# A change to a kernel

A Trainium2 kernel in raw Bass. Each change is traced through the code before it is run; then its result is given, and at the end why.

## The inputs

From the reference program:

~~~python
kernel_name = 'mk_gnn_resnorm_d2_gnn_r8_d2e7c8'
~~~

The reference program's inputs, by name, type and shape:

~~~text
x: float32 [6250, 64]
src: int32 [206250]
dst: int32 [206250]
edge_attr_64: float32 [206250, 64]
L0_gnn_W_l1: float32 [64, 128]
L0_gnn_b_l1: float32 [128]
L0_gnn_W_r1: float32 [64, 128]
L0_gnn_W_l2: float32 [128, 128]
L0_gnn_b_l2: float32 [128]
L0_gnn_W_r2: float32 [128, 128]
L0_gnn_W_out: float32 [128, 64]
L0_gnn_b_out: float32 [64]
L1_gnn_u: float32 [256, 64]
L1_gnn_W1a: float32 [128, 64]
L1_gnn_b1a: float32 [64]
L1_gnn_W1b: float32 [64, 64]
L1_gnn_b1b: float32 [64]
L1_gnn_W2a: float32 [192, 64]
L1_gnn_b2a: float32 [64]
L1_gnn_W2b: float32 [64, 64]
L1_gnn_b2b: float32 [64]
~~~

## The kernel

This version passes the check below. Parts that the changes do not touch are left out, as marked.

~~~python
from contextlib import ExitStack
import math
import concourse.bass as bass
from concourse import mybir
F32 = mybir.dt.float32
BF16 = mybir.dt.bfloat16
FP16 = mybir.dt.float16
I32 = mybir.dt.int32
I16 = mybir.dt.int16
ALU = mybir.AluOpType
ACT = mybir.ActivationFunctionType
AX_X = mybir.AxisListType.X
# ... lines 13 to 15 left out
F = 64
H = 128
EPS = 1e-5
ALPHA = 1.6732632423543772848170429916717
SCALE = 1.0507009873554804934193349852946
# ... lines 21 to 23 left out
GROUP = 8
PAIR = 2
SUB = GROUP // PAIR
# ... lines 27 to 33 left out
SB_GROUPS = 56
SBN = SB_GROUPS * GROUP
NSB = 14
PAIRS = NSB // 2
BODIES = 7
BG = SB_GROUPS // BODIES
BH = SRC_BLOCKS // BODIES
SLOTS = 16
AT_ONCE = 4
CH = 112
# ... lines 44 to 46 left out
NCH = SBN // CH
# ... lines 48 to 50 left out
NEG = -(-E // EG)
ETAIL = E - (NEG - 1) * EG
WIN = 64
RING = 3
DEEP = 6
RG = 7
NR = 6
PG = RG * NR
NEGC = NEG - PG
CELL = 2 * P
NCELL = -(-N // CELL)
PWIN = 256
UT = 4
# ... lines 64 to 77 left out
NTILES = len(TILE_CELL)
UNITS = NTILES // UT
UNIT_RANGE = [r for r, tiles in enumerate(CELL_TILES) for _ in range(sum(tiles) // UT)]
STEPS = UNITS + 3
# ... lines 82 to 84 left out
SLOT_STEPS = [[k for k in range(STEPS) if step_slot(k) == h] for h in range(NEGC)]
# ... lines 86 to 106 left out
def build(nc, x, src, dst, edge_attr, Wl1, bl1, Wr1, Wl2, bl2, Wr2, Wout, bout,
# ... lines 108 to 118 left out
    with ExitStack() as ctx:
        def sb(name, shape, dt):
            return ctx.enter_context(nc.sbuf_tensor(name, shape, dt))
# ... lines 122 to 165 left out
        ident = sb("ident", [P, P], F32)
        zrow = sb("zrow", [P, 512], BF16)
        aggS = sb("aggS", [P, 2, SBN], F32)
        agg3S = sb("agg3S", [F + 1, 2, SBN], F32)
# ... lines 170 to 175 left out
        inv_c = sb("inv_c", [CH, NCH], F32)
        inv = sb("inv", [CH, NSB, NCH], F32)
# ... lines 178 to 180 left out
        hs = sb("hs", [CH, NCH, H], F32)
        ht = sb("ht", [CH, NCH, H], F32)
        hv = sb("hv", [CH, NCH, H], F32)
        hpart = sb("hpart", [CH, 3, NCH, H], BF16)
        Wl2s, Wr2s = sb("Wl2s", [H, H], F32), sb("Wr2s", [H, H], F32)
        Wouts = sb("Wouts", [H, F], F32)
# ... lines 187 to 193 stand in the diff
        shift_b = sb("shift_b", [F, CH], F32)
        WbT = sb("WbT", [F, F + 1], F32)
# ... lines 196 to 218 left out
        at = [0]
# ... lines 220 to 238 left out
        msg_p = [edge_buf(UT * (F + 1)).rearrange("p (j f) -> p j f", j=UT) for _ in range(2)]
# ... lines 240 to 251 left out
        iota_p = edge_buf1(PWIN)
# ... lines 253 to 271 left out
        before, ones16 = sb("before", [P, P], FP16), sb("ones16", [P, P], FP16)
# ... lines 273 to 276 left out
        h1m = [ar1[0:CH, hw + i * NCH * H:hw + (i + 1) * NCH * H].rearrange("p (c f) -> p c f", f=H) for i in range(2)]
        g2S = aggS[:, 0, :]
        h2T = aggS[:, 1, :]
        x2T = agg3S[0:F, 0, :]
        hTs = xTs
        yv = sb("yv", [CH, NCH, F], F32)
        yd = sb("yd", [CH, NCH, F], F32)
        x2c = ar1[0:CH, hw + 2 * NCH * H:hw + 2 * NCH * H + NCH * F].rearrange("p (c f) -> p c f", f=F)
        pc = iota_i[0:CH, 0:NCH * F].bitcast(F32).rearrange("p (c f) -> p c f", f=F)
        st = sb("st", [CH, 4, NCH], F32)
        hr = iota_i[0:CH, :].bitcast(F32).rearrange("p (c f) -> p c f", f=H)
# ... lines 288 to 294 stand in the diff
        cnt_ps = [bank(f"cnt_ps{i}", [P, 512]) for i in range(2)]
        agg_ps = bank("agg_ps", [P, 512])
        agg3_ps = bank("agg3_ps", [P, 512])
        u_ps = bank("u_ps", [P, 512])
        v_ps = bank("v_ps", [P, 512])
        t_ps = bank("t_ps", [P, 512])
        t2_ps = bank("t2_ps", [P, 512])
        pads_set = sem("pads_set")
# ... lines 303 to 328 left out
        hx_in = [sem("hx_in0"), sem("hx_in1")]
        (agg2_ready, agg2_moved, hT_turned, hT_moved, u2_ready, v2_ready, h2_ready, h2_turned, h2_moved, o_ready,
         var_ready, std_ready, x2_ready, x2_kept, x2_turned, x2_moved, pq_ready, p_ready, p_stored, dve2) = (
            sem(n) for n in ("agg2_ready", "agg2_moved", "hT_turned", "hT_moved", "u2_ready", "v2_ready", "h2_ready",
# ... lines 333 to 343 left out
        drel_made, acc_zero, ones_set = sem("drel_made"), sem("acc_zero"), sem("ones_set")
        wt_turned, wt_moved, wts_ready, wts_made = sem("wt_turned"), sem("wt_moved"), sem("wts_ready"), sem("wts_made")
# ... lines 346 to 362 left out
        pm_dst_in, PM_DST_IN = firsts_in, 16
        p_back, P_BACK = part_in[2], 16
        p_split, P_SPLIT = parts_in, 48
        unit_in, UNIT_IN = [rows_ready, win_turned, rel_ready], [NSB, NSB, (SETS + 1) * NSB]
        unit_turned, UNIT_TURNED = win_moved, 2 * NSB
        unit_moved, UNIT_MOVED = hot_ready, NSB * SB_GROUPS
        lanes_spread, LANES_SPREAD = h_relu, NSB
        lanes_hot, LANES_HOT = win_dve, 2 * SETS * NSB
# ... lines 371 to 387 left out
        def general_begins(eng):
            eng.wait_ge(p_stored, 16 * NSB)
            eng.wait_ge(x2_kept, NSB)
# ... lines 391 to 393 left out
        def general_ends(eng):
            eng.wait_ge(p_stored, 2 * 16 * NSB)
            eng.wait_ge(x2_kept, 2 * NSB)
            eng.wait_ge(x2_moved, 2 * NSB)
            eng.wait_ge(pq_ready, 2 * NSB)
        def edges_end(eng):
            eng.wait_ge(acc_added, ADDS)
            eng.wait_ge(seg_ready, NEGC)
            eng.wait_ge(selu_act, 2 * NEGC)
            eng.wait_ge(unit_selu, UNIT_SELU + 2 * UNITS)
        @block.sync
        def _(sp):
            sp.wait_ge(pads_set, 1)
            sp.dma_start(dst_i[0:full, :], dst[0:full * EPP].rearrange("(p j) -> p j", j=EPP)).then_inc(dst_in, 16)
            sp.dma_start(dst_i[full:full + 1, 0:tail], dst[full * EPP:E].rearrange("(p j) -> p j", p=1)).then_inc(dst_in, 16)
            sp.wait_ge(pads_set, 2)
# ... lines 410 to 412 left out
            sp.wait_ge(pads_set, 3)
# ... lines 414 to 426 left out
            sp.wait_ge(lane_moved, 1)
# ... lines 428 to 434 stand in the diff
                sp.dma_start(to if isinstance(to, bass.AP) else to[:, :], frm).then_inc(w2_in, 16)
            sp.wait_ge(pads_set, 4)
# ... lines 437 to 443 left out
            def superblock(s, half):
# ... lines 445 to 449 left out
                sp.dma_start(A_d[bass.ds(s, 1), :, :].rearrange("a p n -> (a p) n"), A_sb[:, half, :]).then_inc(A_stored[half], 16)
# ... lines 451 to 455 left out
            for r, tiles in enumerate(CELL_TILES):
                n, top = sum(tiles), sum(sum(t) for t in CELL_TILES[:r])
                sp.dma_start(sorted_d[top * P:(top + n) * P, :].rearrange("(p t) f -> p (t f)", p=P).rearrange("p (t f) -> p t f", f=2 * (F + 2)),
                             zrow[:, 0:4 * (F + 2)].bitcast(F32).unsqueeze(1).to_broadcast([P, n // 2, 2 * (F + 2)])).then_inc(pm_blank, 16)
            with nc.allow_non_contiguous_dma(reason="the first destination of every range"):
                sp.dma_start(pm_dst[:, :], dst[0:PG * EG].rearrange("(r q) -> r q", q=RG * EG)[:, 0].partition_broadcast(P)).then_inc(pm_dst_in, 16)
# ... lines 462 to 483 left out
            def load_hx(m, half):
                at = NSB - 2 if isinstance(m, int) and m == 0 else m - 2
# ... lines 486 to 615 left out
        def _(pool):
# ... lines 617 to 689 left out
            for r, tiles in enumerate(CELL_TILES):
                top = sum(sum(t) for t in CELL_TILES[:r])
                for b, e in cell_runs(tiles):
                    pool.iota(pm_first[:, r, b:e], [[(tiles + [1])[b], e - b]], top + sum(tiles[:b]), 0,
                              allow_small_or_imprecise_dtypes=True).then_inc(pm_const, 1)
# ... lines 695 to 703 left out
            pool.memset(src_e[:, NEG - 1, :], 0).then_inc(pads_set, 1)
            pool.memset(dst_e[:, NEG - 1, :], NO_NODE).then_inc(pads_set, 1)
# ... lines 706 to 726 left out
                pool.memset(sumT, 0.0).then_inc(g_set, 1)
                general_ends(pool)
# ... lines 729 to 739 stand in the diff
                for j in range(EJ):
                    pool.indirect_dma_start(
                        out=gath[k][:, j * F:(j + 1) * F], out_offset=None, in_=p_d,
                        in_offset=bass.IndirectOffsetOnAxis(ap=src_cur[k][:, j:j + 1], axis=0)).then_inc(gath_in[k], 16)
# ... lines 744 to 746 left out
                pool.sem_inc(pool_at, 1)
                gather(g, k)
# ... lines 749 to 754 stand in the diff
            for g in range(NEGC // DEEP * DEEP, NEGC):
                gather_next(g, g % DEEP)
            pool.wait_ge(flagB, 1)
            left = pool.value_load(flag_i[0:1, 1:2], min_val=0, max_val=1)
            with pool.If_ne(pool.to_reg(left), 0):
                edges_end(pool)
                pool.memset(acc[:, :], 0.0).then_inc(ge_zero, 1)
                def general_gather(g):
                    pool.wait_ge(ge_idx, g + 1)
                    pool.sem_inc(pool_at, 1)
                    for j in range(EJ):
                        pool.indirect_dma_start(
                            out=gath[0][:, j * F:(j + 1) * F], out_offset=None, in_=p_d,
                            in_offset=bass.IndirectOffsetOnAxis(ap=src_cur[0][:, j:j + 1], axis=0)).then_inc(ge_rows, 16)
# ... lines 769 to 775 left out
        def _(act):
            act.wait_ge(iota_set, 9)
            act.activation(iota_code[:, :, :], iota_i[:, 0:P].unsqueeze(2).to_broadcast([P, P, 2]), ACT.Copy, bias=1.0).then_inc(consts, 1)
            act.activation(iota_w[:, :], iota_i[:, 0:WIN], ACT.Copy).then_inc(consts, 1)
            act.wait_ge(lane_made, 1)
            act.activation(comb[:, :, 0:ROW], lane_i.rearrange("p (r c) -> p r c", c=ROW), ACT.Copy).then_inc(lane_moved, 1)
            act.wait_ge(x_in, 32)
            act.activation(X12[:, :, 0:F], x_rows.rearrange("p (b f) -> p b f", f=F), ACT.Copy).then_inc(x1_made, 1)
# ... lines 784 to 838 left out
            act.activation(WbT[:, 0:F], t_ps[0:F, 0:F], ACT.Copy, scale=SCALE).then_inc(wt_moved, 1)
            def load_group(q):
                if q >= PG:
# ... lines 842 to 844 left out
                    act.wait_ge(pm_gone[k], 16 * EJ * (q // PRING))
                act.dma_start(pm_row[:, k, :, 0:F], edge_attr[q * EG:(q + 1) * EG, :].rearrange("(p j) f -> p j f", j=EJ)).then_inc(pm_in[k], 16)
# ... lines 847 to 854 stand in the diff
                act.activation(h2T, t2_ps[:, 0:SBN], ACT.Copy).then_inc(h2_moved, 1)
                if s is not None:
                    load_group(3 * s + 3)
                act.wait_ge(var_ready, m + 1)
                act.activation(st[:, 3, :], st[:, 2, :], ACT.Sqrt, bias=eps_t[0:CH, 0:1], scale=1.0 / F).then_inc(std_ready, 1)
# ... lines 860 to 865 stand in the diff
            def move_agg2(s):
                act.wait_ge(agg2_ready, s + 1)
                act.activation(g2S, agg_ps[:, 0:SBN], ACT.Copy).then_inc(agg2_moved, 1)
# ... lines 869 to 877 left out
            with act.If_ne(act.to_reg(left), 0):
                general_begins(act)
                act.wait_ge(sums_done, 1)
                with act.Fori(0, NSB) as m:
                    act.wait_ge(h_ready, m + NSB)
                    act.sem_inc(act_at, 1)
                    act.activation(agg3S[:, 0, :], sumT[0:F + 1, bass.ds(m * SBN, SBN)], ACT.Copy).then_inc(agg_moved, 2)
                    move_xT(m + NSB)
                act.wait_ge(sums_done, 2)
                with act.Fori(0, NSB) as m:
                    act.wait_ge(u2_ready, m + NSB)
                    act.sem_inc(act_at, 1)
                    act.activation(g2S, sumT[:, bass.ds(m * SBN, SBN)], ACT.Copy).then_inc(agg2_moved, 1)
                    layer2(m + NSB, None, m)
                general_ends(act)
            def indices(h):
                act.activation(src_cur[h % DEEP][:, :], src_e[:, PG + h, :], ACT.Copy).then_inc(idx_made, 1)
            def move_attr(h):
                act.wait_ge(attr_turned, h + 1)
                if h >= RING:
                    act.wait_ge(z_ready, h - RING + 1)
                act.activation(attrT[h % RING], t_ps[:, 0:EJ * F], ACT.Copy).then_inc(attr_moved, 1)
# ... lines 900 to 906 left out
            def split_p(part):
                act.wait_ge(p_split, P_SPLIT + 2 * part) if part else act.wait_ge(p_back, P_BACK + 16)
                act.activation(P3[:, :, part, :], p_rows, ACT.Copy).then_inc(p_split, 1)
            def move_unit(u):
# ... lines 911 to 916 left out
                act.activation(endsT[u % 2], t2_ps[0:2 * UT, UT * F:UT * F + P], ACT.Copy).then_inc(unit_moved, 1)
            def unit_selu_parts(u):
# ... lines 919 to 921 left out
                act.activation(rl_p[u % 2], u_ps[:, 0:UT * F], ACT.Relu, scale=-1.0).then_inc(unit_selu, 1)
# ... lines 923 to 927 left out
            act.activation(acc[:, :], zrow[0:F + 1, 0:1].to_broadcast([F + 1, N + PWIN]), ACT.Copy).then_inc(acc_zero, 1)
            for h in range(2):
                move_attr(h)
# ... lines 931 to 944 stand in the diff
            left = act.value_load(flag_i[0:1, 1:2], min_val=0, max_val=1)
            with act.If_ne(act.to_reg(left), 0):
                edges_end(act)
                with act.Fori(0, NEG) as g:
                    act.wait_ge(ge_added, g + 1)
                    act.sem_inc(act_at, 1)
                    act.activation(src_cur[0][:, :], src_e[:, bass.ds(g, 1), :].rearrange("p a j -> p (a j)"), ACT.Copy).then_inc(ge_idx, 1)
                    act.wait_ge(ge_turned, g + 1)
                    act.activation(attrT[0], t_ps[:, 0:EJ * F], ACT.Copy).then_inc(ge_moved, 1)
# ... lines 954 to 958 left out
            def copy_sums(j):
# ... lines 960 to 962 left out
                act.activation(accS, acc[:, bass.ds(j * (2 * SBN), 2 * SBN)], ACT.Copy).then_inc(accS_moved, 1)
            def first_half(j):
                act.wait_ge(zq_made, j + 1)
                if not isinstance(j, int) or j > 0:
                    act.wait_ge(msg4_made, j)
                act.activation(ex4, yv4, ACT.Exp, bias=ln_alpha[0:CH, 0:1]).then_inc(selu4, 1)
                act.activation(rl4, yv4, ACT.Relu).then_inc(selu4, 1)
# ... lines 970 to 977 stand in the diff
            with act.Fori(0, PAIRS - 2) as j:
# ... lines 979 to 984 left out
            for i, a in enumerate(HALVES4):
                act.wait_ge(centred4, i + 1)
                act.activation(sq_all[:, a, :], y_all[:, a, :], ACT.Square).then_inc(squared4, 1)
# ... lines 988 to 991 left out
        def _(pe):
# ... lines 993 to 1030 left out
            def count_group(s, half, k):
# ... lines 1032 to 1034 left out
                at = (half * SLOTS // 2 + k) % SLOTS * SUB // 2
# ... lines 1036 to 1088 left out
            pe.matmul(t2_ps[0:1, 0:1], chk[0:CH, 0:1], ones_c[0:CH, :], start=True, stop=True, skip_group_check=True).then_inc(chk_sum, 1)
            pe.transpose(t_ps[0:F, 0:F], W1bs[:, :], ident[0:F, 0:F])
            pe.matmul(v_ps[0:F, 0:1], W1bs[:, :], shift_b[:, 0:1], start=True, stop=True, skip_group_check=True).then_inc(wt_turned, 1)
# ... lines 1092 to 1098 stand in the diff
            pe.wait_ge(wts_made, 5)
            def place_group(q):
                r, i = q // RG, q % RG
# ... lines 1102 to 1107 stand in the diff
                pe.matmul(agg_ps[:, 0:SBN], zrow[:, 0:P], zrow[:, 0:SBN], start=True, stop=False, skip_group_check=True)
                if s < 2:
# ... lines 1110 to 1112 left out
                if s == 0:
                    for part in (2, 0, 1):
                        pe.wait_ge(part_in[part], 16)
                        for blk in range(EARLY):
                            pe.matmul(agg_ps[:, 0:SBN], Hsb[:, part, blk, :], Asb(half)[:, blk, :], start=False, stop=True, skip_group_check=True)
# ... lines 1118 to 1120 left out
                    for blk in range(EARLY, SRC_BLOCKS):
                        for part in range(3):
                            ins = pe.matmul(agg_ps[:, 0:SBN], Hsb[:, part, blk, :], Asb(half)[:, blk, :], start=False, stop=True, skip_group_check=True)
                    ins.then_inc(agg2_ready, 1)
# ... lines 1125 to 1136 stand in the diff
            def layer2(m, b, half, arrived=None):
                chunks = [slice(c * CH, (c + 1) * CH) for c in range(NCH)]
                if b == 0:
                    pe.wait_ge(gl_in, arrived) if arrived is not None else pe.wait_ge(hx_in[half], (m - half) * 16 + 32 + 16 * half)
# ... lines 1141 to 1144 left out
                    ins.then_inc(hT_turned, 1)
                    pe.wait_ge(agg2_moved, m + 1)
                    for c in range(NCH):
                        ins = pe.matmul(u_ps[0:CH, c * H:(c + 1) * H], g2S[:, chunks[c]], Wl2s[:, :], start=True, stop=True)
                    ins.then_inc(u2_ready, 1)
                if b == 1:
                    pe.wait_ge(hT_moved, m + 1)
                    for c in range(NCH):
                        ins = pe.matmul(v_ps[0:CH, c * H:(c + 1) * H], hTs[:, chunks[c]], Wr2s[:, :], start=True, stop=True)
                    ins.then_inc(v2_ready, 1)
# ... lines 1155 to 1159 left out
                if b == 3:
                    pe.wait_ge(h2_moved, m + 1)
# ... lines 1162 to 1164 left out
                if b == 5:
                    pe.wait_ge(x2_ready, m + 3)
                    pe.sem_inc(pe_at, 1)
                    for c in range(NCH):
                        ins = pe.transpose(cnt_ps[1][0:F, chunks[c]], x2c[:, c, :], ident[0:CH, 0:CH])
# ... lines 1170 to 1173 left out
                        ins = pe.matmul(agg3_ps[0:CH, c * 2 * F:(c + 1) * 2 * F], x2T[:, chunks[c]], Wxx[:, :], start=True, stop=True)
                    ins.then_inc(pq_ready, 1)
# ... lines 1176 to 1182 stand in the diff
                general_begins(pe)
                pe.wait_ge(x_ones, 2)
# ... lines 1185 to 1187 left out
                with pe.Fori(0, NSB) as m:
                    for b in range(BODIES):
# ... lines 1190 to 1192 left out
            pe.matmul(t2_ps[:, 0:NEG], ones_r[:, :], base_f, start=True, stop=True).then_inc(bases_ready, 1)
            pe.matmul(t2_ps[:, 256:256 + NR * NCELL], ones16[:, :], pm_total[:, :, :], start=True, stop=True, skip_group_check=True).then_inc(bases_ready, 1)
            pe.wait_ge(chkB_made, 3)
            pe.matmul(t2_ps[0:1, 0:1], chk[:, 7:8], ones_c[:, :], start=True, stop=True).then_inc(chkB_sum, 1)
            def turn_attr(h):
                k = h % DEEP
                pe.wait_ge(attr_in[k], 16 * (h // DEEP + 1) + (16 if h == NEGC - 1 else 0))
                if h >= 1:
                    pe.wait_ge(attr_moved, h)
                for c in range(EJ // 2):
                    ins = pe.transpose(t_ps[:, c * P:(c + 1) * P], attr[k][:, c * P:(c + 1) * P], ident[:, :])
                ins.then_inc(attr_turned, 1)
            def attr_product(h):
                pe.wait_ge(attr_moved, h + 1)
                if h >= 2:
                    pe.wait_ge(msg_made, h - 1)
                for c in range(EJ // 2):
                    ins = pe.matmul(cnt_ps[h % 2][:, c * P:(c + 1) * P], attrT[h % RING][:, c * P:(c + 1) * P], Wedge[:, :], start=True, stop=True)
                ins.then_inc(z_ready, 1)
            def window_sums(h):
                pe.wait_ge(msg_made, h + 1)
                if h >= 1:
                    pe.wait_ge(acc_added, CONV_ADDS[h - 1])
                for j in range(EJ):
                    ins = pe.matmul(agg3_ps[0:F + 1, 0:WIN], msg[h % RING][:, j, :], hot[h % RING][:, j, :], start=(j == 0), stop=(j == EJ - 1))
                ins.then_inc(seg_ready, 1)
            def turn_unit(u):
# ... lines 1220 to 1225 left out
                pe.transpose(t2_ps[0:2 * UT, UT * F:UT * F + P], ends_p[k], ident[:, :]).then_inc(unit_turned, 1)
            def spread_lanes(u):
                pe.wait_ge(unit_moved, UNIT_MOVED + u + 1)
                if u >= 1:
                    pe.wait_ge(lanes_hot, LANES_HOT + u)
                for j in range(UT):
                    ins = pe.matmul(v_ps[:, j * P:(j + 1) * P], pick[:, j, :], endsT[u % 2], start=True, stop=True)
                ins.then_inc(lanes_spread, 1)
# ... lines 1234 to 1247 left out
            def unit_sums(u):
                pe.wait_ge(unit_msg, UNIT_MSG + u + 1)
                pe.wait_ge(lanes_hot, LANES_HOT + min(u + 2, UNITS))
                if u >= 1:
                    pe.wait_ge(acc_added, UNIT_ADDS[u - 1])
                for j in range(UT):
                    ins = pe.matmul(agg_ps[0:F + 1, 0:PWIN], msg_p[u % 2][:, j, :], hot_p[u % 2][:, j, :],
                                    start=(j == 0), stop=(j == UT - 1), skip_group_check=True)
                ins.then_inc(unit_summed, 1)
# ... lines 1257 to 1282 stand in the diff
                def general_messages(g, arrived):
                    pe.wait_ge(ge_in, arrived)
                    for c in range(EJ // 2):
                        ins = pe.transpose(t_ps[:, c * P:(c + 1) * P], attr[0][:, c * P:(c + 1) * P], ident[:, :])
# ... lines 1287 to 1308 left out
            def turn_msg(j):
                if not isinstance(j, int) or j > 0:
                    pe.wait_ge(msg4_moved, j * 2)
# ... lines 1312 to 1334 left out
        def _(dve):
            n0 = [0]
            def step(ins):
                n0[0] += 1
                ins.then_inc(dve0, 1)
                dve.wait_ge(dve0, n0[0])
# ... lines 1341 to 1382 left out
            def make_hot(s, half, first, end):
                for t in range(first, end, AT_ONCE):
                    g = s * SB_GROUPS + t
                    at = (half * SLOTS // 2 + t) % SLOTS
                    slots = slice(at * SUB // 2, (at + AT_ONCE) * SUB // 2)
                    dve.wait_ge(groups_summed, g + AT_ONCE)
                    for hot_rows, turned, n in ((lane_hot, laneT, P), (code_hot, codeT, CODES)):
                        ins = dve.tensor_tensor(hot_rows[:, slots], iota_code[:, 0:n, :].unsqueeze(1).to_broadcast([P, AT_ONCE * SUB // 2, n, 2]),
                                                turned[:, bass.ds(g * SUB, AT_ONCE * SUB)].rearrange("p (s c) -> p s c", c=2).unsqueeze(2).to_broadcast(
                                                    [P, AT_ONCE * SUB // 2, n, 2]), ALU.is_equal)
                    ins.then_inc(hot_ready, AT_ONCE)
# ... lines 1394 to 1404 left out
            def grid(ap, f):
                return ap[0:CH, 0:NCH * f].rearrange("p (c f) -> p c f", f=f)
            def wide(ap, f):
                return ap.unsqueeze(2).to_broadcast([CH, NCH, f])
            def every(ap, f):
                return ap.unsqueeze(1).to_broadcast([CH, NCH, f])
            def layer(m, at=None):
                general = at is not None
                at = m if at is None else at
                i = [0]
                def link(ins):
                    i[0] += 1
                    ins.then_inc(layer_dve, 1)
                    dve.wait_ge(layer_dve, m * 4 + i[0])
# ... lines 1419 to 1458 left out
            def inverses(i):
                dve.tensor_scalar(inv[:, :, :], cnt_all[:, :, :], 1.0, None, ALU.max).then_inc(inv_made, 1)
                dve.wait_ge(inv_made, 2 * i + 1)
                dve.reciprocal(inv[:, :, :], inv[:, :, :]).then_inc(inv_made, 1)
# ... lines 1463 to 1467 left out
            dve.tensor_scalar(flag_i[0:1, 0:1], t2_ps[0:1, 0:1], float(E), None, ALU.not_equal).then_inc(flags, 1)
            dve.wait_ge(w2_in, 16 * 18)
            dve.tensor_scalar(u0b[:, :], shift_b[:, :], 0.0, u0[:, 0:1], ALU.mult, ALU.add).then_inc(wts_made, 1)
            dve.wait_ge(wt_turned, 1)
            dve.tensor_tensor(WbT[:, F:F + 1], v_ps[0:F, 0:1], b1bcol[:, :], ALU.add).then_inc(wts_made, 1)
# ... lines 1473 to 1480 stand in the diff
                link(dve.tensor_tensor(yd[:, :, :], yv[:, :, :], wide(st[:, 1, :], F), ALU.add))
                link(dve.tensor_tensor(yv[:, :, :], yd[:, :, :], yd[:, :, :], ALU.mult))
                dve.tensor_reduce(st[:, 2, :], yv[:, :, :], AX_X, ALU.add).then_inc(var, 1)
                dve.wait_ge(std, m + 1)
                link(dve.reciprocal(st[:, 0, :], st[:, 3, :]))
            def sort_group(q):
# ... lines 1487 to 1494 left out
                dve.tensor_tensor_scan(pm_scan[:, :, :].rearrange("p b j -> p (b j)"), pm_keep[:, :, :].rearrange("p b j -> p (b j)"),
                                       pm_hot[:, :, :].rearrange("p b j -> p (b j)"), 0.0, ALU.mult, ALU.add).then_inc(pm_scanned, 1)
            def slot_group(q):
                r, i, k = q // RG, q % RG, q % PRING
                dve.wait_ge(pm_off, PM_OFF + q + 1)
                step(dve.tensor_tensor(pm_slot[:, :, :], pm_scan[:, :, :], t_ps[:, SBN:SBN + NCELL].unsqueeze(2).to_broadcast([P, NCELL, EJ]), ALU.add))
                step(dve.scalar_tensor_tensor(pm_fits[:, :, :], pm_slot[:, :, :], 1.0 / P, pm_first[:, r, 1:NCELL + 1].unsqueeze(2).to_broadcast([P, NCELL, EJ]),
                                              ALU.mult, ALU.is_le))
                step(dve.tensor_tensor(pm_fits[:, :, :], pm_fits[:, :, :], pm_hot[:, :, :], ALU.mult))
                step(dve.tensor_tensor(pm_slot[:, :, :], pm_slot[:, :, :], pm_fits[:, :, :], ALU.mult))
                step(dve.tensor_reduce(pm_rank[:, :], pm_slot[:, :, :].rearrange("p b j -> p j b"), AX_X, ALU.add))
                step(dve.scalar_tensor_tensor(pm_else[:, :], pm_rank[:, :], 0.0, pm_own[:, k, :], ALU.is_equal, ALU.mult))
                dve.scalar_tensor_tensor(pm_to[:, k, :], pm_rank[:, :], -1.0, pm_else[:, :], ALU.add, ALU.add).then_inc(pm_rows, 1)
                to = pm_seen[:, (i + 1) % 2, :] if i < RG - 1 else pm_total[:, r, :]
                step(dve.tensor_tensor(to, pm_seen[:, i % 2, :], pm_scan[:, :, EJ - 1], ALU.add))
                if i == RG - 1 and r < NR - 1:
                    step(dve.tensor_copy(pm_seen[:, 0, :], pm_first[:, r + 1, 0:NCELL]))
            def layer2(m, half, at=None, s=None):
                i = [0]
                at = m if at is None else at
                def link(ins):
# ... lines 1516 to 1531 stand in the diff
                normalise(link, None, var_ready, std_ready, m)
                if not isinstance(m, int) or m > 0:
                    dve.wait_ge(x2_kept, m)
                dve.tensor_tensor(x2c[:, :, :], yd[:, :, :], wide(st[:, 0, :], F), ALU.mult).then_inc(x2_ready, 1)
                if s is not None and s < NSB:
                    slot_group(3 * s + 1)
# ... lines 1538 to 1541 left out
                if not isinstance(m, int) or m > 0:
                    dve.wait_ge(p_stored, m * 16)
                dve.tensor_tensor(pc[:, :, :], pq[:, :, 0:F], every(b1as[:, :], F), ALU.add).then_inc(p_ready, 1)
            dve.wait_ge(pm_dst_in, PM_DST_IN + 16)
            dve.wait_ge(pm_const, PM_CONST + 9 + sum(len(cell_runs(t)) for t in CELL_TILES))
            step(dve.tensor_scalar(pm_below[:, :], pm_dst[:, :], -1.0, None, ALU.add))
            step(dve.tensor_copy(pm_seen[:, 0, :], pm_first[:, 0, 0:NCELL]))
            sort_group(0)
            for q in range(3):
                slot_group(q)
                sort_group(q + 1)
# ... lines 1553 to 1559 stand in the diff
            def general_sums(rows, i):
                dve.wait_ge(g_set, 2 * i + 2)
                dve.wait_ge(feat_in, 16 * (N // GN) * (i + 1))
                with dve.Fori(0, E // GE) as c:
                    dve.wait_ge(ends_in, c * 32 + 32 * (i * (E // GE) + 1))
                    dve.sem_inc(dve_at, 1)
                    with dve.Fori(0, GE) as e:
                        of = dve.value_load(ends[0:1, 0, bass.ds(e, 1)], min_val=0, max_val=N - 1)
                        to = dve.value_load(ends[0:1, 1, bass.ds(e, 1)], min_val=0, max_val=N - 1)
                        dve.tensor_tensor(sumT[0:rows, bass.ds(to, 1)], sumT[0:rows, bass.ds(to, 1)],
                                          featT[0:rows, bass.ds(of, 1)], ALU.add).then_inc(col_added, 1)
# ... lines 1571 to 1605 left out
            dve.tensor_tensor(drel, dst_e, t2_ps[:, 0:NEG].unsqueeze(2).to_broadcast([P, NEG, EJ]), ALU.subtract).then_inc(drel_made, 1)
# ... lines 1607 to 1611 left out
            dve.wait_ge(chkB_made, 2)
            dve.tensor_tensor(chk[:, 7:8], chk[:, 5:6], chk[:, 6:7], ALU.subtract).then_inc(chkB_made, 1)
# ... lines 1614 to 1622 stand in the diff
                dve.tensor_tensor(cnt_ps[h % 2][:, 0:EJ * F], cnt_ps[h % 2][:, 0:EJ * F], gath[h % DEEP], ALU.add).then_inc(z_made, 1)
            def make_hot(h):
                if h >= RING:
                    dve.wait_ge(seg_ready, h - RING + 1)
                dve.tensor_tensor(hot[h % RING], agg3_ps[:, WIN:2 * WIN].unsqueeze(1).to_broadcast([P, EJ, WIN]),
                                  drel[:, PG + h, :].unsqueeze(2).to_broadcast([P, EJ, WIN]), ALU.is_equal).then_inc(hot_made, 1)
            def make_message(h):
                dve.wait_ge(selu_act, h * 2 + 2)
                z3, e3 = (b.rearrange("p (j f) -> p j f", f=F) for b in (cnt_ps[h % 2][:, 0:EJ * F], ex[h % 2]))
                dve.scalar_tensor_tensor(msg[h % RING][:, :, 0:F], z3, 0.0, e3, ALU.max, ALU.add).then_inc(msg_made, 1)
# ... lines 1633 to 1644 left out
            def make_lanes(u):
# ... lines 1646 to 1651 left out
                dve.tensor_scalar(lane_p[u % 2][:, 0, :], v_ps[:, :], lane_col[:, 0:1], None, ALU.is_equal)
                dve.tensor_scalar(lane_p[u % 2][:, 1, :], v_ps[:, :], lane_col[:, 1:2], None, ALU.is_equal).then_inc(lanes_hot, 1)
            def make_unit_message(u):
                dve.wait_ge(unit_selu, UNIT_SELU + 2 * u + 2)
                z3, e3 = (b.rearrange("p (j f) -> p j f", f=F) for b in (u_ps[:, 0:UT * F], ex_p[u % 2]))
                dve.scalar_tensor_tensor(msg_p[u % 2][:, :, 0:F], z3, 0.0, e3, ALU.max, ALU.add).then_inc(unit_msg, 1)
            def add_unit(u):
# ... lines 1659 to 1680 stand in the diff
            with dve.If_ne(dve.to_reg(left), 0):
                edges_end(dve)
                dve.sem_inc(ge_added, 1)
                dve.wait_ge(ge_zero, 1)
                def general_edges(g, arrived):
# ... lines 1686 to 1694 left out
                    with dve.Fori(0, P) as e:
                        for j in range(EJ):
                            to = dve.value_load(dst_row[0:1, bass.ds(e * EJ + j, 1)], min_val=0, max_val=N + WIN - 1)
                            dve.tensor_tensor(acc[:, bass.ds(to, 1)], acc[:, bass.ds(to, 1)],
                                              (u_ps, v_ps)[j // 4][0:F + 1, bass.ds(e + (j % 4) * P, 1)], ALU.add).then_inc(ge_col, 1)
# ... lines 1700 to 1768 left out
~~~

## The check

Each version is built for the chip and then run in the instruction-level simulator with its race detector on. The run must end, and the outputs must be finite and agree with the reference within bounds. A version can fail by a data race, a semaphore race, a deadlock, NaN or inf, wrong values, a read of memory that it has not written, or a refusal by the build. The simulator fills memory that was never written with NaN and refuses most reads of bytes that still belong to an earlier tile.

## Change 1, to the kernel above

~~~diff
--- before.py
+++ after.py
@@ -187,7 +187,8 @@
         bl2s, bouts = sb("bl2s", [CH, H], F32), sb("bouts", [CH, F], F32)
         Wxx = sb("Wxx", [F, 2 * F], F32)
         Wedge = sb("Wedge", [P, 2 * F], F32)
-        W1bs, W2am, W2au, W2bs = (sb(n, [F, F], F32) for n in ("W1bs", "W2am", "W2au", "W2bs"))
+        W1bs, W2am, W2au = (sb(n, [F, F], F32) for n in ("W1bs", "W2am", "W2au"))
+        W2bs = sb("W2bs", [F + 1, F], F32)
         b1as, b2as, b2bs = (sb(n, [CH, F], F32) for n in ("b1as", "b2as", "b2bs"))
         b1bcol, u0 = sb("b1bcol", [F, 1], F32), sb("u0", [F, 1], F32)
         u0b = sb("u0b", [F, CH], F32)
@@ -288,7 +289,7 @@
         zero_c = sb("zero_c", [CH, NCH], F32)
         src_cur = [sb(f"src_cur{i}", [P, EJ], I32) for i in range(DEEP)]
         ex4, rl4, yv4, zm4, msg4 = (b[0:CH, 0:2 * NCH * F] for b in (ex[0], rl[0], gath[0], gath[1], gath[2]))
-        msgT4 = agg3S[0:F, :, :].rearrange("p a n -> p (a n)")
+        msgT4 = agg3S[:, :, :].rearrange("p a n -> p (a n)")
         y_all = x2all.rearrange("p m c f -> p (m c) f")
         sq_all = q2all.rearrange("p m c f -> p (m c) f")
         st4 = hot[0].rearrange("p j n -> p (j n)")[0:CH, 0:3 * NSB * NCH].rearrange("p (a m) -> p a m", a=3)
@@ -428,7 +429,7 @@
             sp.dma_start(table.rearrange("(p r) c -> p (r c)", p=P), comb.rearrange("p r c -> p (r c)")).then_inc(table_out, 16)
             for to, frm in ((Wl2s, Wl2), (Wr2s, Wr2), (Wouts, Wout), (bl2s, bl2.partition_broadcast(CH)),
                             (bouts, bout.partition_broadcast(CH)), (Wxx[:, 0:F], W1a[0:F, :]), (Wxx[:, F:2 * F], W2a[0:F, :]),
-                            (W1bs, W1b), (W2am, W2a[F:2 * F, :]), (W2au, W2a[2 * F:3 * F, :]), (W2bs, W2b),
+                            (W1bs, W1b), (W2am, W2a[F:2 * F, :]), (W2au, W2a[2 * F:3 * F, :]), (W2bs[0:F, :], W2b),
                             (b1as, b1a.partition_broadcast(CH)), (b2as, b2a.partition_broadcast(CH)),
                             (b2bs, b2b.partition_broadcast(CH)), (b1bcol, b1b.rearrange("(f a) -> f a", a=1)),
                             (u0, u[0:1, :].rearrange("a f -> f a"))):
@@ -729,11 +730,6 @@
             pool.wait_ge(agg2_ready, NSB)
             for k in range(RING):
                 pool.memset(msg[k][:, :, F:F + 1], 1.0).then_inc(acc_zero, 1)
-            pool.wait_ge(x2_kept, NSB)
-            pool.wait_ge(p_stored, 16 * NSB)
-            pool.iota(iota_p, [[1, PWIN]], 1, 0, allow_small_or_imprecise_dtypes=True).then_inc(acc_zero, 1)
-            for k in range(2):
-                pool.memset(msg_p[k][:, :, F:F + 1], 1.0).then_inc(acc_zero, 1)
             pool.wait_ge(edges_in, 96)
             pool.wait_ge(p_stored, 16 * NSB)
             def gather(g, k):
@@ -749,6 +745,10 @@
             for k in range(DEEP):
                 pool.wait_ge(idx_made, k + 1)
                 gather(k, k)
+                if k == 0:
+                    pool.iota(iota_p, [[1, PWIN]], 1, 0, allow_small_or_imprecise_dtypes=True).then_inc(acc_zero, 1)
+                    for i in range(2):
+                        pool.memset(msg_p[i][:, :, F:F + 1], 1.0).then_inc(acc_zero, 1)
             with pool.Fori(1, NEGC // DEEP) as r:
                 for k in range(DEEP):
                     gather_next(r * DEEP + k, k)
@@ -847,8 +847,9 @@
                 for a, frm in enumerate((src, dst)):
                     act.dma_start(pm_ends[:, k, a, :], frm[q * EG:(q + 1) * EG].rearrange("(p j) -> p j", j=EJ)).then_inc(pm_in[k], 16)
             def layer2(m, s=None, at=None):
-                act.wait_ge(hT_turned, m + 1)
-                act.activation(hTs[:, :], t_ps[:, 0:SBN], ACT.Copy).then_inc(hT_moved, 1)
+                if not isinstance(m, int) or m < NSB - 1:
+                    act.wait_ge(hT_turned, m + 1)
+                    act.activation(hTs[:, :], t_ps[:, 0:SBN], ACT.Copy).then_inc(hT_moved, 1)
                 if s is not None:
                     load_group(3 * s + 2)
                 act.wait_ge(h2_turned, m + 1)
@@ -860,6 +861,9 @@
                 act.wait_ge(x2_turned, m + 1)
                 act.activation(x2T, cnt_ps[1][0:F, 0:SBN], ACT.Copy).then_inc(x2_moved, 1)
                 act.activation(x2all[:, bass.ds(at, 1), :, :].rearrange("p a c f -> p (a c) f"), x2c[:, :, :], ACT.Copy).then_inc(x2_kept, 1)
+                if s == NSB - 1:
+                    act.wait_ge(hT_turned, NSB)
+                    act.activation(hTs[:, :], t2_ps[:, 0:SBN], ACT.Copy).then_inc(hT_moved, 1)
                 if s is not None:
                     load_group(3 * s + 4)
                     move_agg2(s)
@@ -931,14 +935,15 @@
             for h in range(NEGC):
                 if h < 3:
                     split_p(h)
-                if h + 2 < NEGC:
-                    move_attr(h + 2)
                 selu_parts(h)
                 if h + DEEP < NEGC:
                     indices(h + DEEP)
                 for k in SLOT_STEPS[h]:
                     if 2 <= k < UNITS + 2:
                         unit_selu_parts(k - 2)
+                if h + 2 < NEGC:
+                    move_attr(h + 2)
+                for k in SLOT_STEPS[h]:
                     if k < UNITS:
                         move_unit(k)
             act.wait_ge(flagB, 1)
@@ -970,8 +975,8 @@
             def move_msg(j):
                 act.wait_ge(msg4_turned, j + 1)
                 act.wait_ge(y_ready, j + 1)
-                act.activation(msgT4[:, 0:SBN], t_ps[0:F, 0:SBN], ACT.Copy).then_inc(msg4_moved, 1)
-                act.activation(msgT4[:, SBN:2 * SBN], t2_ps[0:F, 0:SBN], ACT.Copy).then_inc(msg4_moved, 1)
+                act.activation(msgT4[0:F, 0:SBN], t_ps[0:F, 0:SBN], ACT.Copy).then_inc(msg4_moved, 1)
+                act.activation(msgT4[0:F, SBN:2 * SBN], t2_ps[0:F, 0:SBN], ACT.Copy).then_inc(msg4_moved, 1)
             copy_sums(0)
             first_half(0)
             copy_sums(1)
@@ -1092,7 +1097,7 @@
             pe.wait_ge(wts_made, 1)
             pe.wait_ge(flags, 1)
             pe.matmul(t2_ps[0:CH, 0:F], u0b[:, :], W2au[:, :], start=True, stop=True)
-            pe.matmul(t2_ps[0:CH, F:2 * F], shift_b[:, :], W2bs[:, :], start=True, stop=True, skip_group_check=True)
+            pe.matmul(t2_ps[0:CH, F:2 * F], shift_b[:, :], W2bs[0:F, :], start=True, stop=True, skip_group_check=True)
             pe.wait_ge(wt_moved, 1)
             pe.wait_ge(wts_made, 2)
             pe.matmul(t2_ps[0:F + 1, 2 * F:3 * F], WbT[:, :], W2am[:, :], start=True, stop=True, skip_group_check=True).then_inc(wts_ready, 1)
@@ -1102,6 +1107,21 @@
                 pe.wait_ge(pm_scanned, PM_SCANNED + q + 1)
                 pe.matmul(t_ps[:, SBN:SBN + NCELL], before[:, :], pm_scan[:, :, EJ - 1], start=True, stop=False, skip_group_check=True)
                 pe.matmul(t_ps[:, SBN:SBN + NCELL], ones16[:, :], pm_seen[:, i % 2, :], start=False, stop=True, skip_group_check=True).then_inc(pm_off, 1)
+            def turn_last():
+                pe.wait_ge(hx_in[1], (NSB - 2) * 16 + 48)
+                pe.wait_ge(h2_moved, NSB - 1)
+                for c in range(NCH):
+                    ins = pe.transpose(t2_ps[:, c * CH:(c + 1) * CH], h1m[1][:, c, :], ident[0:CH, 0:CH])
+                ins.then_inc(hT_turned, 1)
+            def last_terms():
+                pe.wait_ge(hT_moved, NSB)
+                for c in range(NCH):
+                    ins = pe.matmul(v_ps[0:CH, c * H:(c + 1) * H], hTs[:, c * CH:(c + 1) * CH], Wr2s[:, :], start=True, stop=True)
+                ins.then_inc(v2_ready, 1)
+                pe.wait_ge(agg2_moved, NSB)
+                for c in range(NCH):
+                    ins = pe.matmul(u_ps[0:CH, c * H:(c + 1) * H], g2S[:, c * CH:(c + 1) * CH], Wl2s[:, :], start=True, stop=True)
+                ins.then_inc(u2_ready, 1)
             def sums2(s, half, m=None):
                 if s > 0:
                     pe.wait_ge(agg2_moved, s)
@@ -1125,12 +1145,16 @@
                     place_group(2)
                     return
                 for b in range(BODIES):
+                    if s == NSB - 1 and b == BODIES - 1:
+                        turn_last()
                     for blk in range(b * BH, (b + 1) * BH):
                         for part in range(3):
                             ins = pe.matmul(agg_ps[:, 0:SBN], Hsb[:, part, blk, :], Asb(half)[:, blk, :], start=False,
                                             stop=(part == 2), skip_group_check=True)
                     if b == BODIES - 1:
                         ins.then_inc(agg2_ready, 1)
+                    if s == NSB - 1 and b == BODIES - 1:
+                        last_terms()
                     layer2(m, b, 1 - half)
                     if b in (1, 3, 6):
                         place_group(3 * s + (1, 3, 6).index(b))
@@ -1176,7 +1200,7 @@
             sums2(0, 0)
             for s in range(1, NSB):
                 sums2(s, s % 2, s - 1)
-            for b in range(BODIES):
+            for b in range(2, BODIES):
                 layer2(NSB - 1, b, 1)
             left = pe.value_load(flag_i[0:1, 0:1], min_val=0, max_val=1)
             with pe.If_ne(pe.to_reg(left), 0):
@@ -1257,26 +1281,26 @@
             pe.wait_ge(p_ready, NSB)
             pe.wait_ge(flagB, 1)
             turn_attr(0)
-            for h in range(2):
-                attr_product(h)
-                turn_attr(h + 1)
+            attr_product(0)
+            turn_attr(1)
             for h in range(NEGC):
-                window_sums(h)
-                if h + 2 < NEGC:
-                    attr_product(h + 2)
-                if h + 3 < NEGC:
-                    turn_attr(h + 3)
                 for k in SLOT_STEPS[h]:
                     if k >= 3:
                         unit_sums(k - 3)
+                    if 1 <= k < UNITS + 1:
+                        spread_lanes(k - 1)
                     if k == 2:
                         pe.wait_ge(p_split, P_SPLIT + 5)
                     if 2 <= k < UNITS + 2:
                         unit_product(k - 2)
-                    if 1 <= k < UNITS + 1:
-                        spread_lanes(k - 1)
+                if h + 1 < NEGC:
+                    attr_product(h + 1)
+                if h + 2 < NEGC:
+                    turn_attr(h + 2)
+                for k in SLOT_STEPS[h]:
                     if k < UNITS:
                         turn_unit(k)
+                window_sums(h)
             left = pe.value_load(flag_i[0:1, 1:2], min_val=0, max_val=1)
             with pe.If_ne(pe.to_reg(left), 0):
                 edges_end(pe)
@@ -1473,8 +1497,8 @@
             dve.wait_ge(wts_ready, 1)
             dve.tensor_tensor(c2[:, :], t2_ps[0:CH, 0:F], b2as[:, :], ALU.add).then_inc(wts_made, 1)
             dve.tensor_copy(Wc[:, :], t2_ps[0:F + 1, 2 * F:3 * F]).then_inc(wts_made, 1)
-            dve.tensor_scalar(W2bs[:, :], W2bs[:, :], SCALE, None, ALU.mult).then_inc(wts_made, 1)
-            step(dve.tensor_tensor(b2bs[:, :], t2_ps[0:CH, F:2 * F], b2bs[:, :], ALU.add))
+            dve.tensor_scalar(W2bs[0:F, :], W2bs[0:F, :], SCALE, None, ALU.mult)
+            dve.tensor_tensor(W2bs[F:F + 1, :], t2_ps[F:F + 1, F:2 * F], b2bs[F:F + 1, :], ALU.add).then_inc(wts_made, 1)
             def normalise(link, to, var, std, m):
                 link(dve.tensor_reduce(st[:, 0, :], yv[:, :, :], AX_X, ALU.add))
                 link(dve.tensor_scalar(st[:, 1, :], st[:, 0, :], -1.0 / F, None, ALU.mult))
@@ -1516,16 +1540,23 @@
                     i[0] += 1
                     ins.then_inc(dve2, 1)
                     dve.wait_ge(dve2, m * 11 + i[0])
+                last = isinstance(m, int) and m == NSB - 1
+                if last:
+                    dve.wait_ge(v2_ready, m + 1)
+                    link(dve.tensor_tensor(hv[:, :, :], grid(v_ps, H), every(bl2s[:, :], H), ALU.add))
+                link(dve.tensor_tensor(inv_c[:, :], inv[:, bass.ds(at, 1), :].rearrange("p a c -> p (a c)"), zero_c[:, :], ALU.add))
                 dve.wait_ge(u2_ready, m + 1)
-                link(dve.tensor_tensor(inv_c[:, :], inv[:, bass.ds(at, 1), :].rearrange("p a c -> p (a c)"), zero_c[:, :], ALU.add))
                 link(dve.tensor_tensor(ht[:, :, :], grid(u_ps, H), wide(inv_c[:, :], H), ALU.mult))
-                dve.wait_ge(v2_ready, m + 1)
-                link(dve.tensor_tensor(hv[:, :, :], grid(v_ps, H), every(bl2s[:, :], H), ALU.add))
+                if not last:
+                    dve.wait_ge(v2_ready, m + 1)
+                    link(dve.tensor_tensor(hv[:, :, :], grid(v_ps, H), every(bl2s[:, :], H), ALU.add))
                 link(dve.tensor_tensor(ht[:, :, :], ht[:, :, :], hv[:, :, :], ALU.add))
                 dve.tensor_scalar(hs[:, :, :], ht[:, :, :], 0.0, None, ALU.max).then_inc(h2_ready, 1)
                 if s is not None and s < NSB:
                     slot_group(3 * s)
                     sort_group(3 * s + 1)
+                if s == NSB:
+                    slot_group(PG - 1)
                 dve.wait_ge(o_ready, m + 1)
                 link(dve.tensor_tensor(yd[:, :, :], grid(cnt_ps[0], F), every(bouts[:, :], F), ALU.add))
                 link(dve.tensor_tensor(yv[:, :, :], yd[:, :, :], xm[:, half, :, :], ALU.add))
@@ -1553,7 +1584,7 @@
             for s in range(1, NSB + 1):
                 dve.wait_ge(hx_in[(s - 1) % 2], (s - 1) // 2 * 32 + 32 + 16 * ((s - 1) % 2))
                 layer2(s - 1, (s - 1) % 2, (s - 3) % NSB, s)
-                if s < NSB:
+                if s < NSB - 1:
                     slot_group(3 * s + 2)
                 if s < NSB - 1:
                     sort_group(3 * s + 3)
@@ -1614,9 +1645,8 @@
             dve.wait_ge(chkB_sum, 1)
             step(dve.tensor_tensor(chk_p[0:1, 0:1], t2_ps[0:1, 0:1], chk_p[0:1, 2:3], ALU.add))
             dve.tensor_scalar(flag_i[0:1, 1:2], chk_p[0:1, 0:1], float(E + PG + NR * NCELL), None, ALU.not_equal).then_inc(flagB, 1)
-            dve.wait_ge(acc_zero, 1 + RING + 3)
-            dve.wait_ge(x2_kept, NSB)
-            step(dve.tensor_tensor(y_all, y_all, b2bs[:, :].unsqueeze(1).to_broadcast([CH, NSB * NCH, F]), ALU.add))
+            dve.wait_ge(acc_zero, RING + 1)
+            step(dve.memset(agg3S[F:F + 1, :, :], 1.0))
             def add_terms(h):
                 dve.wait_ge(gath_in[h % DEEP], (h // DEEP + 1) * (16 * EJ))
                 dve.wait_ge(z_ready, h + 1)
@@ -1659,22 +1689,24 @@
                 dve.wait_ge(unit_summed, UNIT_SUMMED + u + 1)
                 add_window(RG * UNIT_RANGE[u], PWIN, agg_ps[0:F + 1, 0:PWIN], UNIT_ADDS[u])
             step(dve.tensor_copy(agg3_ps[:, WIN:2 * WIN], iota_w[:, :]))
-            step(dve.tensor_copy(agg_ps[:, PWIN:2 * PWIN], iota_p))
             for h in range(NEGC):
                 if h < 2:
                     split_p(h)
                 add_terms(h)
+                if h == 1:
+                    dve.wait_ge(acc_zero, 1 + RING + 3)
+                    step(dve.tensor_copy(agg_ps[:, PWIN:2 * PWIN], iota_p))
                 if h > 0:
                     add_sums(h - 1)
-                make_hot(h)
-                make_message(h)
                 for k in SLOT_STEPS[h]:
                     if 1 <= k < UNITS + 1:
                         make_lanes(k - 1)
+                    if k >= 3:
+                        add_unit(k - 3)
                     if 2 <= k < UNITS + 2:
                         make_unit_message(k - 2)
-                    if k >= 3:
-                        add_unit(k - 3)
+                make_hot(h)
+                make_message(h)
             add_sums(NEGC - 1)
             dve.wait_ge(flagB, 1)
             left = dve.value_load(flag_i[0:1, 1:2], min_val=0, max_val=1)
~~~

### Trace

1. The diff, in order:
   - W2bs grows to `[F + 1, F]`, and msgT4 views all 65 partitions of agg3S. The W2b load is sliced.
   - Pool: the iota_p and msg_p fills move behind `gather(0, 0)`. A wait on x2_kept and a duplicate wait on p_stored go.
   - ACT: the last superblock's hTs copy moves and reads t2_ps. The edge loop is reordered, and move_msg is sliced.
   - PE: turn_last and last_terms are added, bodies 0 and 1 of the last layer2 go, and the edge loop is reordered.
   - DVE: W2bs row F is built. layer2 is reordered for the last m, and slot_group(41) moves. The acc_zero wait drops from 7 to 4. A ones row replaces the b2bs add, the iota copy moves to h == 1, and the edge loop is reordered.

2. W2bs. SP writes rows 0:64, and the PE matmul takes `W2bs[0:F, :]`. DVE then scales those rows and adds t2_ps row 64 to b2bs row 64. All operands start at partition 64. shift_b is 112 columns wide, so row 64 of the product is written. The wts_made increments are u0b, WbT, c2, Wc and W2bs row F, five in all, as `wait_ge(wts_made, 5)` needs. The two DVE writes touch disjoint partitions.

3. msgT4. Row F is filled by `dve.memset(agg3S[F:F + 1, :, :], 1.0)`. The printed late writer, move_msg, touches rows 0:F only. The bias then enters as 1 times row F of W2bs. The consuming matmul is in lines left out, and its text is unchanged.

4. Last superblock, s = 13, b = 6. turn_last waits hx_in[1] >= 12*16+48 = 240, the same value as the old formula for m = 13, half = 1. It waits h2_moved >= 13, which ACT gives in layer2(12), so t2_ps has been read. It raises hT_turned to 14. Does ACT reach its copy? It first needs x2_turned 13, from PE body 5, already issued. It then makes hT_moved 14, load_group(43) returns since 43 >= 42, and move_agg2(13) waits agg2_ready 14, issued by PE before last_terms. No cycle.

5. v_ps and u_ps in last_terms: ACT's hT_moved 14 follows x2_turned 13, which follows DVE's x2_ready for m = 12, after DVE read both banks. DVE's last layer2 takes v2_ready first and still makes the same number of links, so the stride of 11 stays right. slot_group(41) reads t_ps, while the last m no longer transposes into t_ps in bodies 0 and 1. place_group(41) precedes layer2(13), and its sort_group(41) comes in DVE's pass s = 13. This closes.

6. Pool's lost x2_kept wait. Could iota_p overwrite x2c while ACT still reads it? gather(0, 0) waits idx_made >= 1. The printed producer is ACT's `indices`, defined after layer2 in ACT's stream, and ACT is strict FIFO by the Trainium skill's ScalarE queue statement. That chain covers x2_kept, and p_stored remains.

7. Edge loops. At slot h PE runs attr_product(h+1), which waits msg_made h, made by make_message(h-1). turn_attr(h+2) waits attr_moved h+2, from ACT's iteration h-1. window_sums(h) comes last and waits msg_made h+1; DVE needs only z_ready h+1, from PE's previous slot. For a step k, spread_lanes(k-1) needs move_unit(k-1), turned one step earlier. Two steps sharing one slot would wait on a turn placed after them; step_slot is left out, so that is not decided here. unit_sums(k-3) waits lanes_hot k-1, from the previous step. No cycle appears with one step per slot.

8. acc_zero. Its increments are: ACT's acc fill, A; Pool's three msg fills, P1 to P3; then iota_p, P4, and two msg_p fills, P5 and P6. The total is 1+3+3 = 7. The old wait was for 7, so only the full set met it. The new `dve.wait_ge(acc_zero, RING + 1)` is for 4. Intended set: A, P1, P2, P3. Can P1, P2, P3, P4 meet it without A?

9. P4 follows gather(0, 0) in program order, which needs edges_in 96, p_stored and idx_made >= 1. None of those names A unless idx_made 1 comes after A in ACT's stream. The printed ACT order is: the acc fill at line 928, two move_attr calls, then `for h in range(NEGC)` at 931. In that loop the calls are `indices(h + DEEP)`, starting from index 6. So indices 0 to 5, if ACT makes them, are issued between the definition of `indices` and line 928, ahead of A, in lines left out. idx_made can therefore be 1 while the long acc copy of 65 partitions by N + 256 columns has not finished.

10. Schedule: ACT issues indices 0 to 5 and starts A. Pool sees idx_made 1, issues eight gathers and runs iota, so acc_zero becomes 4 by P1 to P4 without A. On another schedule A arrives first and the 4 is A plus P1 to P3. Two different sets of increments meet one wait, and nothing printed orders A before P4. Does flagB or another wait order A for Pool? Pool's flagB wait comes only after the gathers, so it does not.

11. Does the data suffer too? At h == 1 DVE waits acc_zero >= 7 before its first add_sums, so acc, iota_p and msg_p are all complete. The msg fills P1 to P3 are in both sets. The memset of agg3S row F does not depend on A. The values therefore stay right, and what remains is the ambiguous wait.

12. The iota copy into agg_ps columns 256 to 511 at h == 1 precedes unit sums, which need k >= 3. The printed lines of DVE's make_lanes for k = 1 touch v_ps. No conflict is seen in the printed lines.

13. Weighing. The last-superblock rework, the bias row and the loop reorder hold up. The wait for 4 on a semaphore shared by ACT and Pool, with a seventh-count producer now free to run early, is the first fault expected, as a semaphore race. The hidden placement of the first six `indices` calls is the remaining doubt, and next to it a two-step slot.

Verdict before the run: it fails with a semaphore race (chance of passing: 29 in 100).

### Result

The version failed with a semaphore race.

~~~text
SemaphoreRace: DVE (I-27834) waits for semaphore $210 acc_zero >= 4, which can be met by Pool (I-2919) (incremented it to 1), Pool (I-2920) (incremented it to 2), Pool (I-2921) (incremented it to 3), Activation (I-6012) (incremented it to 4) and also by Pool (I-2919) (incremented it to 1), Pool (I-2920) (incremented it to 2), Pool (I-2921) (incremented it to 3), Pool (I-2949) (incremented it to 5), Pool (I-2950) (incremented it to 6), Pool (I-2951) (incremented it to 7): on hardware the wait may pass after either.
~~~

## Trying a fix

Steps 8 to 10 found it: DVE's `acc_zero >= 4` counts Pool I-2919 to I-2921, then either Activation I-6012 or I-2949, the `iota_p` fill. Pool must wait for the fourth increment before that fill; this needs no new semaphore.

~~~diff
--- before.py
+++ after.py
@@ -747,4 +747,5 @@
                 gather(k, k)
                 if k == 0:
+                    pool.wait_ge(acc_zero, RING + 1)
                     pool.iota(iota_p, [[1, PWIN]], 1, 0, allow_small_or_imprecise_dtypes=True).then_inc(acc_zero, 1)
                     for i in range(2):
~~~

With Pool's last three increments ordered after ACT's, 4 can only mean the ACT fill and three `msg` fills, while 7 still means all. ACT's fill likely needs no later gather, so no cycle is expected, though its left-out lines leave some doubt. By this wait too Pool follows ACT's earlier `x2_kept` copies. A second fault, such as two steps in one slot or a hidden buffer alias, is the main remaining risk. Chance of passing: 77 in 100.

The patched version passed the check.

The run confirms that Pool's wait removes the ambiguity and that the ACT fill, on whose left-out lines the try had to guess, waits for nothing behind Pool's wait; a chip did not run the patched version. It cures the fault but orders more than needed: `gather(1, 1)` to `gather(5, 5)` can no longer overlap the ACT `acc` fill, if their indices are made before it, as step 9 infers; the index writes for later gathers stand behind that fill in any case. The wait and three fills could instead stand after the `for k in range(DEEP)` loop; that placement was not run.

## Why change 1 failed

A wait fails the check if increments outside one fixed set can help meet it. For a wait for at least a count, an uncounted increment is safe when ordered after the wait or after the increments that the wait counted. Before the change `1 + RING + 3`, the whole total, protected these lines. By the code a chip would likely keep its values, since the first printed `add_sums` follows the later wait for that total.

The trace in hindsight. The forecast was right, by the right cause. Steps 8 to 10 decided it, and step 11 rightly kept the values apart from the ambiguity. The result bears out step 9: nothing ordered Pool's late increments after Activation's. Step 7 is false in "DVE needs only z_ready h+1": `add_terms` also waits on `gath_in`, `make_hot` on `seg_ready` from h = RING, and `make_message` on `selu_act`. Its conclusion stands in the printed order. Step 13 is false in "now free to run early": the change moves those fills later, behind `gather(0, 0)`, and the old Pool waits on `x2_kept` and `p_stored` did not put them after Activation's fill either. What made the race is the lowered count. Steps 6, 7 and 12 rest on left-out buffer placement and `step_slot`; step 5 rests on a left-out `sort_group` call. Step 12 speaks only for the printed lines of `make_lanes`, some lines of which are left out. Apart from Pool's added wait, which also puts `iota_p` behind the `x2_kept` copies of step 6, the patched version keeps those parts unchanged, and it passed.

To carry over. When a wait for at least a count asks for less than the semaphore's full total, list the increments that it counts, and check that every other increment is ordered after the wait or after those counted. Lowering a wait from the full total calls for this check even where no producer has moved.
